# A change to a kernel

A Trainium2 kernel in raw Bass. Each change is traced through the code before it is run; then its result is given, and at the end why.

## The inputs

From the reference program:

~~~python
kernel_name = 'mk_adaln_d1_jaxref_r8_5e3a0b'
~~~

The reference program's inputs, by name, type and shape:

~~~text
L0_attn_x: float32 [4, 1024, 128]
L0_attn_W_q: float32 [128, 128]
L0_attn_W_k: float32 [128, 128]
L0_attn_W_v: float32 [128, 128]
L0_attn_W_o: float32 [128, 128]
L0_ffn_sg: float32 [352, 128]
L0_ffn_su: float32 [352, 128]
L0_ffn_sd: float32 [128, 352]
L0_ffn_rg: float32 [7, 352, 128]
L0_ffn_ru: float32 [7, 352, 128]
L0_ffn_rd: float32 [7, 128, 352]
L0_ffn_wr: float32 [7, 128]
L0_ffn_rb: float32 [7]
L0_c: float32 [4, 128]
L0_wmod: float32 [128, 768]
~~~

## The kernel

This version passes the check below. Parts that the changes do not touch are left out, as marked.

~~~python
from contextlib import ExitStack
import numpy as np
import concourse.bass as bass
from concourse import mybir
F32 = mybir.dt.float32
BF16 = mybir.dt.bfloat16
I32 = mybir.dt.int32
F32R = mybir.dt.float32r
ALU = mybir.AluOpType
ACT = mybir.ActivationFunctionType
AX = mybir.AxisListType
B, S, D = 4, 1024, 128
NH, DK = 16, 8
HQ = 4
NG = NH // HQ
NQ = B * NG
T = 128
TB = S // T
NT = B * TB
CH = 512
NP = 3
RUNS = ((0, NP), (0, 2), (0, 1))
KR = sum(b - a for a, b in RUNS) * DK
KM = KR + NP
HG = 64
HC = HQ // 2
VW = 32
NE, NI = 7, 352
# ... lines 29 to 33 left out
CG = CH // T
# ... lines 35 to 37 left out
GT = NT // GRP
GC = GB * S // CH
# ... lines 40 to 46 left out
for _name, _w in (("before", T), ("ones", T), ("steps", GT), ("tiles", STG), ("token", NT), ("pad", RW), ("spare", ST)):
# ... lines 48 to 50 left out
STEPS = [(c, k, max(0, k - CG * c) * T) for c in range(S // CH) for k in range(CG * (c + 1))]
NS = len(STEPS)
HEAD_BANKS = [
    [(0, 0, T, True), (2, 0, 3 * T, True)],
    [(1, 0, 2 * T, True), (5, CH, 2 * T, True)],
    [(3, 0, CH, True)],
    [(4, CH, T, True), (6, CH, 3 * T, True)],
    [(7, CH, CH, True)],
] + [[(q, 0, CH, False)] for q in range(CG, TB)]
assert TB == 2 * CG == 8 and sum(w for bank in HEAD_BANKS for _, _, w, _ in bank) == T * TB * (TB + 1) // 2
SLOTS = 3
STEP_COST = 60
RING = 3
def head_pieces(j):
    order = [("masked" if bank[0][3] else "plain", tuple((q, k0, w) for q, k0, w, _ in bank)) for bank in HEAD_BANKS]
    return [(kind, 2 * j + g, what) for kind, what in order for g in range(2)]
def piece_cost(kind, what):
    return sum(w + 70 for _, _, w in what)
def quad_pieces(n):
    near = [("max", n + 1) + x for x in head_pieces(1)] if n + 1 < NQ else []
    far = [("max", n + 2) + x for x in head_pieces(0)] if n + 2 < NQ else []
    whole = sum(piece_cost(k, w) for j in range(HC) for k, _, w in head_pieces(j))
    slots, total = [], 0
    for s, (_, _, q0) in enumerate(STEPS):
        for j in range(SLOTS):
            total += STEP_COST + CH - q0
            slots.append((total, s * SLOTS + j))
    plan, at = [], 0
    for k, (_, group, kind, h, what) in enumerate(near + far):
        slot = next((x for end, x in slots if at < end * whole / total), NS * SLOTS - 1)
        if near and k == len(near) + min(3, len(far)):
            plan.append((slot, "shift", n + 1, None, None))
        plan.append((slot, kind, group, h, what))
        at += piece_cost(kind, what)
    if near and not far:
        plan.append((8 * SLOTS, "shift", n + 1, None, None))
    units = {NQ - 2: range(4), NQ - 1: range(4, 2 * (B - 1))}.get(n, ())
    if units:
# ... lines 89 to 92 left out
        first = 3 * SLOTS if n == NQ - 2 else 2
        plan += [(first + k * (NS * SLOTS - first - 2) // len(order), kind, n, None, u)
                 for k, (kind, u) in enumerate(order)]
    out = []
    for x in range(NS * SLOTS):
        if x == 3 * SLOTS and n:
            out.append((x, "norm", n - 1, None, 1))
        if x == 7 * SLOTS:
            out.append((x, "norm", n, None, 0))
        out += [e for e in plan if e[0] == x]
    return out
def first_pieces():
    out = [(None, kind, 0, h, what) for j in range(HC) for kind, h, what in head_pieces(j)]
    out.append((None, "shift", 0, None, None))
    return out + [(None, kind, 1, h, what) for kind, h, what in head_pieces(0)]
RING_PIECES, RING_AT = [], {}
for _n, _pieces in [("first", first_pieces())] + [(n, quad_pieces(n)) for n in range(NQ)] + [("last", [(None, "norm", NQ - 1, None, 1)])]:
# ... lines 110 to 115 stand in the diff
                cos_d, sin_d, eye_d, tri_d, cst_d, ones_d, out_d):
    qs_d = nc.dram_tensor("q_parts_scratch", [NQ, NP, DK * HQ, S], BF16, kind="Internal").ap()
    ks_d = nc.dram_tensor("k_parts_scratch", [NQ, NP, DK * HQ, S], BF16, kind="Internal").ap()
    slot_d = nc.dram_tensor("slot_rows_scratch", [ST * T, RW], F32, kind="Internal").ap()
    y_d = nc.dram_tensor("routed_results_scratch", [TOP * B * S + ST * T, D], F32, kind="Internal").ap()
    ctx = ExitStack()
    with ctx:
        def sb(name, shape, dt=F32, at=None):
            return (at or ctx).enter_context(nc.sbuf_tensor(name, shape, dt))
        def sem(name):
            return ctx.enter_context(nc.semaphore(name))
# ... lines 127 to 143 left out
        o_quads = xn[:].rearrange("p t d -> p (t d)").rearrange("p (k n e) -> p k n e", k=TB, n=NQ)
        o_rows = xn[:].rearrange("p t d -> p (t d)").rearrange("p (k b d) -> p k b d", k=TB, b=B)
        stats = sb("stats", [T, NT, 6])
        mean = sb("mean", [T, NT])
        part_a = sb("part_a", [T, NT])
        part_b = sb("part_b", [T, NT])
        rstd = sb("rstd", [T, NT])
        rb = sb("rb", [128, NE])
        nbias = sb("nbias", [T, NT])
        oT = sb("oT", [D, 2, CH])
        wr = sb("wr", [D, NE])
        hT = sb("hT", [D, 2, CH])
        att = ExitStack()
        v_all = sb("v_all", [T, NQ, TB, HQ * DK], at=att)
        qa, ka = [None] * 3, [None] * 3
# ... lines 159 to 171 stand in the diff
        pre = ExitStack()
        wq = sb("wq", [D, 2, D], at=pre)
        wk = sb("wk", [D, 2, D], at=pre)
        wv = sb("wv", [D, D], at=pre)
        c_t = sb("c_t", [D, B], at=pre)
        c_s = sb("c_s", [D, B], at=pre)
        c_b = sb("c_b", [D, B, 128], at=pre)
        wmod = sb("wmod", [D, 6, D], at=pre)
        cos = sb("cos", [128, S], at=pre)
        sin = sb("sin", [128, S], at=pre)
        rot = sb("rot", [128, 2, 2, 2, CH], at=pre)
        qk_parts = sb("qk_parts", [128, 2, 2, NP, S], BF16, at=pre)
        pre.close()
        probs = [sb(f"probs{m}", [T, HQ, CH], at=att) for m in range(4)]
        ws_hi = sb("ws_hi", [D, 2, NI], F32R, at=att)
        ws_lo = sb("ws_lo", [D, 2, NI], F32R, at=att)
        w_raw = sb("w_raw", [D, 2, 2, NI], at=att)
        wds = sb("wds", [128, len(IC), D], at=att)
        wds_gated = sb("wds_gated", [128, B, len(IC), D], at=att)
        gtmp = outT
        att.close()
# ... lines 193 to 224 left out
        sgs = sb("sgs", [128, 3, CH], at=shared_only)
        hid = sb("hid", [128, 2, len(IC), CH], at=shared_only)
# ... lines 227 to 233 left out
        ps = ctx.enter_context(nc.psum_tensor("ps", [128, 8, CH], F32))
# ... lines 235 to 242 left out
        s_link = sem("s_link")
# ... lines 244 to 261 left out
        s_hT = sem("s_hT")
        s_qk = sem("s_qk")
        s_prod = sem("s_prod")
        s_sum = sem("s_sum")
        s_hi = sem("s_hi")
        s_rest = sem("s_rest")
        s_mid = sem("s_mid")
        s_v = sem("s_v")
        s_v_free = sem("s_v_free")
        s_parts = sem("s_parts")
        s_spill = [sem(f"s_spill{m}") for m in range(2)]
# ... lines 273 to 278 stand in the diff
        s_scores = sem("s_scores")
        s_exp = sem("s_exp")
        s_mask = sem("s_mask")
        s_pv = sem("s_pv")
        s_outT = sem("s_outT")
        s_v4 = sem("s_v4")
        s_ot = sem("s_ot")
        s_oT = sem("s_oT")
        s_proj = sem("s_proj")
        s_x2 = sem("s_x2")
        s_var2 = sem("s_var2")
# ... lines 290 to 305 left out
        s_silu = sem("s_silu")
        s_hid = sem("s_hid")
# ... lines 308 to 315 left out
        s_ws_lo = sem("s_ws_lo")
# ... lines 317 to 341 left out
        s_y_sum = sem("s_y_sum")
        s_res = sem("s_res")
        s_out = sem("s_out")
        block = ctx.enter_context(nc.Block())
        def quad(i, r):
            return 3 * i + r
        def third(i, r):
            return i + r // 3
        def ring_bank(x):
            return 5 + x % RING
        def ring_written(eng, x):
# ... lines 353 to 359 stand in the diff
                body((n - 1) // 3, (n - 1) % 3 + 1)
        def slot_steps(eng, first, last, body):
            for s in range(first, last + 1):
                body(0, s)
        def tile(i, r, lag):
            t = SU * i + (r - lag)
            if isinstance(t, int) and not 0 <= t < ST:
                return None
            return t, (r - lag) % SB, SU // SB * i + (r - lag) // SB
        FIRST_PART = (slice(0, TB), slice(TB, NT))
        TURN = (5, 6)
        GROUPED = 7
        PART = (slice(0, (B - 1) * TB), slice((B - 1) * TB, NT))
# ... lines 373 to 375 left out
        def needs(eng, semaphore, value):
            if not (isinstance(value, int) and value <= 0):
                eng.wait_ge(semaphore, value)
        @block.sync
        def _(sp):
            sp.dma_start(c_t[:], c_d).then_inc(s_c, 16)
            xv = x_d.rearrange("(t p) d -> p t d", p=T)
            for b in range(B):
                sp.dma_start(xs[:, b * TB:(b + 1) * TB, :], xv[:, b * TB:(b + 1) * TB, :]).then_inc(s_x[b], 16)
            for dst, src in ((wo[:], wo_d), (tri[:], tri_d), (wr[:], wr_d),
                             (rb[:], rb_d[0:1, :].to_broadcast((128, NE))), (cst[:], cst_d)):
                sp.dma_start(dst, src).then_inc(s_in, 16)
            for m in range(3):
                for g in range(2):
                    sp.dma_start(ka[m][g * HG + KR:g * HG + KM, :], ones_d.bitcast(BF16)).then_inc(s_ones, 16)
            def spill(b):
                for p, cut in enumerate((s_hi, s_mid, s_parts)):
                    for w, scr in enumerate((qs_d, ks_d)):
                        sp.wait_ge(cut, (b * 2 + 1) * 2 + w + 1)
                        at = NP - 1 - p if w else p
                        dst = scr[b * NG:(b + 1) * NG, at, :, :].rearrange("g r s -> r g s")
                        sp.dma_start(dst, qk_parts[:, b % 2, w, p, :]).then_inc(s_spill[b % 2], 16)
            def load_quad(i, r):
# ... lines 399 to 401 left out
                for g in range(2):
                    at = g * HG
                    for first, stop in RUNS:
                        rows_in = (stop - first) * DK
                        q0, k0 = first * DK, (NP - stop) * DK
                        dst_q = qa[m][at:at + rows_in, :].rearrange("r (j s) -> r j s", j=HC)
                        dst_k = ka[m][at:at + rows_in, :].rearrange("r (j s) -> r j s", j=HC)
                        sp.dma_start(dst_q, q[g, q0:q0 + rows_in, :, :]).then_inc(s_qk_in[m], 16)
                        sp.dma_start(dst_k, k[g, k0:k0 + rows_in, :, :]).then_inc(s_qk_in[m], 16)
                        at += rows_in
            def load_shift(i, r):
                m = r % 3
                sp.wait_ge(s_mparts, quad(i, r) + 1)
                for g in range(2):
                    for p in range(NP):
                        row = g * HG + KR + p
                        sp.dma_start(qa[m][row:row + 1, :].rearrange("o (a t) -> o a t", t=T),
                                     mparts[m][g * HC * TB:(g + 1) * HC * TB, p, :]).then_inc(s_m_in[m], 16)
            UNIT = 16 * 2 * NP
            for b in range(B):
                spill(b)
                if b < 2:
                    sp.wait_ge(s_spill[b % 2], UNIT)
                    load_quad(0, b)
            for m in range(2):
                sp.wait_ge(s_spill[m], B // 2 * UNIT)
            load_shift(0, 0)
            sp.dma_start(w_raw[:, 0, 0, :], sw_g_d[0, :, :]).then_inc(s_ws_in, 16)
            sp.dma_start(w_raw[:, 0, 1, :], sw_u_d[0, :, :]).then_inc(s_ws_in, 16)
            for c, (i0, w) in enumerate(IC):
                sp.dma_start(wds[0:w, c, :], sw_d_d[0, i0:i0 + w, :]).then_inc(s_wds, 16)
            def body(i, r):
                n = quad(i, r)
                if not (isinstance(i, int) and n + 2 >= NQ):
                    if not (isinstance(i, int) and n == 0):
                        sp.wait_ge(s_scores, n * (2 * NS))
                    load_quad(i, r + 2)
                if not (isinstance(i, int) and n + 1 >= NQ):
                    load_shift(i, r + 1)
                if isinstance(i, int) and n == NQ - 2:
                    pad0, _ = CST["pad"]
                    sp.wait_ge(s_in, 16 * 5)
                    sp.dma_start(slot_d.rearrange("(t p) c -> p t c", p=T),
                                 cst[:, pad0:pad0 + RW].unsqueeze(1).to_broadcast((T, ST, RW))).then_inc(s_pad_out, 16)
            quads(sp, body)
            def load_expert(e):
                if e == 0:
                    sp.wait_ge(s_ws_lo, 1)
                elif e >= 2:
                    sp.wait_ge(s_wlo, e - 1)
                sp.dma_start(w_raw[:, e % 2, 0, :], sw_g_d[1 + e, :, :]).then_inc(s_wraw[e % 2], 16)
# ... lines 453 to 459 stand in the diff
                load_expert(e)
            sp.wait_ge(s_scatter[0], 16 * TOP * GT)
            def load_rows(i, r):
                at = tile(i, r, -SB - 1)
                if at:
                    t, j, times = at
                    needs(sp, s_rowT, t - SB + 1)
                    needs(sp, s_meta, t - SB + 1)
                    sp.dma_start(srow[:, j, :], slot_d[bass.ds(t * T, T), :]).then_inc(s_srow[j], 16)
            stop = (ST - SB - 1) // SU
            second = (STG - SB - 1) // SU
            for s in range(-SB - 1, SU):
                load_rows(0, s)
            with sp.Fori(1, second) as i:
                for r in range(SU):
                    load_rows(i, r)
            sp.wait_ge(s_scatter[1], 16 * TOP * GT)
            with sp.Fori(second, stop) as i:
# ... lines 478 to 481 left out
            def read_results(g):
                for j in range(SB):
                    sp.wait_ge(s_y_out[j], 16 * ((STG * (g + 1) + SB - 1 - j) // SB))
                for n in range(g * GC, (g + 1) * GC):
                    for k in range(TOP):
                        sp.dma_start(y_in[k][:, n * CG:(n + 1) * CG, :], yv[k, :, n * CG:(n + 1) * CG, :]).then_inc(s_y_in[n], 16)
            def store(g):
                for n in range(g * GC, (g + 1) * GC):
                    sp.wait_ge(s_res, n + 1)
                    sp.dma_start(ov[:, n * CG:(n + 1) * CG, :], xs[:, n * CG:(n + 1) * CG, :]).then_inc(s_out, 16)
# ... lines 492 to 497 left out
            sp.wait_ge(s_out, 16 * NC)
        @block.gpsimd
        def _(pool):
# ... lines 501 to 506 left out
            def values(i, r):
                m = r % 3
                nc.gpsimd.tensor_copy(v4[m][:, :, :, 0:DK],
                                      v_all[:, bass.ds(quad(i, r), 1), :, :].rearrange("p n k (h d) -> p (n k) h d", h=HQ)
                                      ).then_inc(s_v4, 1)
            for n in range(2 * B):
                b, cols = n // 2, slice(n % 2 * CH, (n % 2 + 1) * CH)
                for w in range(2):
                    pool.wait_ge(s_mid, n * 2 + w + 1)
                    pool.sem_inc(s_seen_pool, 1)
                    nc.gpsimd.tensor_tensor(qk_parts[:, b % 2, w, 2, cols], rot[:, n % 2, w, 1, :], qk_parts[:, b % 2, w, 1, cols],
                                            ALU.subtract).then_inc(s_parts, 1)
            pool.wait_ge(s_v_free, 2 * B)
            values(0, 0)
            def gates():
                pool.wait_ge(s_raw, 4)
                pool.wait_ge(s_in, 16 * 5)
                for k, g in enumerate((gate_a, gate_b)):
                    row = g[:].rearrange("p b d -> p (b d)")
                    sign, mag = gtmp[:, 0, :], gtmp[:, 1, :]
                    nc.gpsimd.tensor_scalar(sign, row, 0.0, 2.0, ALU.is_ge, ALU.mult).then_inc(s_gsign, 1)
# ... lines 528 to 530 left out
                    nc.gpsimd.tensor_tensor(mag, row, sign, ALU.mult).then_inc(s_gmag, 1)
                    pool.wait_ge(s_gmag, 2 * k + 1)
                    nc.gpsimd.tensor_scalar(mag, mag, 0.25, None, ALU.max).then_inc(s_gmag, 1)
                    pool.wait_ge(s_gmag, 2 * k + 2)
                    nc.gpsimd.tensor_tensor(row, sign, mag, ALU.mult).then_inc(s_gates, 1)
                    pool.wait_ge(s_gates, k + 1)
                nc.gpsimd.tensor_scalar(mod2_rows[:, 1, :, :], mod2_rows[:, 1, :, :], 1.0, None, ALU.add).then_inc(s_gates, 1)
                nc.gpsimd.tensor_tensor(wo_gated[:], wo[:].unsqueeze(1).to_broadcast((D, B, D)), gate_a[:], ALU.mult).then_inc(s_wo, 1)
                pool.wait_ge(s_gates, 3)
            def shared_weights():
                pool.wait_ge(s_ws_hi, 1)
                nc.gpsimd.tensor_tensor(ws_lo[:], w_raw[:, 0, :, :], ws_hi[:].bitcast(F32), ALU.subtract).then_inc(s_ws_lo, 1)
                pool.wait_ge(s_wds, 16 * len(IC))
# ... lines 544 to 549 stand in the diff
                    if not (isinstance(i, int) and n == 0):
# ... lines 551 to 556 stand in the diff
                    pool.sem_inc(s_seen_pool, 1)
                    p = probs[s % 4][:, :, 0:T]
                    nc.gpsimd.affine_select(out=p, in_=p, compare_op=ALU.is_ge, fill=0.0, base=0,
                                            pattern=[[0, HQ], [1, T]], channel_multiplier=-1).then_inc(s_mask, 1)
# ... lines 561 to 566 stand in the diff
                                             rows[:, t, :], None).then_inc(s_scatter[t // GT], 16)
            def modulate_rows(n):
                b, ts = n * CG // TB, slice(n * CG, (n + 1) * CG)
                pool.wait_ge(s_tp2, n + 1)
                pool.sem_inc(s_seen_pool, 1)
                nc.gpsimd.tensor_tensor(rows[:, ts, 0:D], rows[:, ts, 0:D],
                                        mod2_rows[:, 1, b:b + 1, :].to_broadcast((T, CG, D)), ALU.mult).then_inc(s_scaled, 1)
                pool.wait_ge(s_scaled, n + 1)
                pool.sem_inc(s_seen_pool, 1)
                nc.gpsimd.tensor_tensor(rows[:, ts, 0:D], rows[:, ts, 0:D],
                                        mod2_rows[:, 0, b:b + 1, :].to_broadcast((T, CG, D)), ALU.add).then_inc(s_rows, 1)
# ... lines 578 to 595 left out
            def slot_step(i, r):
                at = tile(i, r, -2)
                if at:
# ... lines 599 to 604 left out
                    nc.gpsimd.tensor_tensor(s_dest[:, d:d + 1], srow[:, j, bass.ds(D + NE + e, 1)].bitcast(I32),
                                            cst[:, bass.ds(CST["spare"][0] + t, 1)].bitcast(I32), ALU.add).then_inc(s_meta, 1)
                at = tile(i, r, 3)
                if at:
# ... lines 609 to 611 left out
                    pool.sem_inc(s_seen_pool, 1)
# ... lines 613 to 630 left out
        def _(act):
# ... lines 632 to 640 left out
            for g, ts in enumerate(FIRST_PART):
# ... lines 642 to 644 left out
            def normalise1(n):
                act.wait_ge(s_rstd, 1)
                for t in range(n * CG, (n + 1) * CG):
                    last = nc.scalar.activation(xn[:, t, :], xs[:, t, :], ACT.Identity, scale=rstd[:, t:t + 1],
                                                bias=nbias[:, t:t + 1])
                last.then_inc(s_xn, 1)
            def modulate(n):
                b, u = n // 2, n % 2
                act.wait_ge(s_tp, n + 1)
                act.sem_inc(s_seen_act, 1)
                nc.scalar.activation(hT[:, u, :], ps[:, u, :], ACT.Identity, scale=mod1[:, 0, b:b + 1],
                                     bias=mod1[:, 1, b:b + 1]).then_inc(s_hT, 1)
            def project(n):
                b, u, cols = n // 2, n % 2, slice(n % 2 * CH, (n % 2 + 1) * CH)
                for w in range(2):
                    act.wait_ge(s_sum, n * 2 + w + 1)
                    nc.scalar.activation(qk_parts[:, b % 2, w, 0, cols], rot[:, u, w, 0, :], ACT.Copy).then_inc(s_hi, 1)
                for w in range(2):
                    act.wait_ge(s_rest, n * 2 + w + 1)
                    nc.scalar.activation(qk_parts[:, b % 2, w, 1, cols], rot[:, u, w, 1, :], ACT.Copy).then_inc(s_mid, 1)
                act.wait_ge(s_v, n + 1)
                act.sem_inc(s_seen_act, 1)
                nc.scalar.activation(
                    v_all[:, b * NG:(b + 1) * NG, u * CG:(u + 1) * CG, :].rearrange("p g j e -> p j g e"),
                    ps[:, 6 + u, :].rearrange("p (j g e) -> p j g e", j=CG, g=NG), ACT.Copy).then_inc(s_v_free, 1)
            modulate(0)
            modulate(1)
            normalise1(2)
            for n in range(2 * B):
                if n + 3 < 2 * B:
                    normalise1(n + 3)
                project(n)
                if n + 2 < 2 * B:
                    modulate(n + 2)
# ... lines 679 to 684 stand in the diff
                if n:
                    ring_written(act, RING_INDEX["norm", n - 1, None, c])
                nc.scalar.activation(outT[:, c, :], ps[:, 4, :], ACT.Copy).then_inc(s_outT, 1)
            def body(i, r):
                n = quad(i, r)
                first = isinstance(i, int) and n == 0
                for s, (c, k, q0) in enumerate(STEPS):
                    if not (first and s < 4):
                        act.wait_ge(s_pv, n * NS + s - 3)
                    for h in range(2):
# ... lines 695 to 700 stand in the diff
                        copy_out(i, r, 0)
# ... lines 702 to 707 stand in the diff
                act.wait_ge(s_var2, g + 1)
                nc.scalar.activation(rstd[:, ts], rstd[:, ts], ACT.Sqrt).then_inc(s_std2, 1)
            def normalise(n):
                act.wait_ge(s_rstd2, 1 if n * CG < PART[0].stop else 2)
                for t in range(n * CG, (n + 1) * CG):
                    last = nc.scalar.activation(rows[:, t, 0:D], xs[:, t, :], ACT.Identity, scale=rstd[:, t:t + 1],
                                                bias=nbias[:, t:t + 1])
                last.then_inc(s_xn2, 1)
            def modulate2(n):
                b, u = n * CG // TB, n % 2
                act.wait_ge(s_tp2, n + 1)
                needs(act, s_lg, n - 3)
                needs(act, s_split2, n - 3)
                act.sem_inc(s_seen_act, 1)
                nc.scalar.activation(turned(n), ps[:, TURN[u], :], ACT.Identity, scale=mod2[:, 0, b:b + 1],
                                     bias=mod2[:, 1, b:b + 1]).then_inc(s_hT2, 1)
                nc.scalar.activation(h2_hi[:, n * CH:(n + 1) * CH], ps[:, TURN[u], :], ACT.Identity,
                                     scale=mod2[:, 0, b:b + 1], bias=mod2[:, 1, b:b + 1]).then_inc(s_h2_hi, 1)
            def first_part(e):
                act.wait_ge(s_wraw[e % 2], 32 * (e // 2 + 1))
                nc.scalar.activation(w_hi[:, e, :, :], w_raw[:, e % 2, :, :], ACT.Copy).then_inc(s_whi, 1)
# ... lines 729 to 731 left out
            def silu(n):
                for c, (i0, w) in enumerate(IC):
# ... lines 734 to 740 left out
            for u in range(2):
                act.wait_ge(s_ot, u + 1)
                nc.scalar.activation(oT[:, u, :], ps[:, u, :], ACT.Copy).then_inc(s_oT, 1)
# ... lines 744 to 776 left out
            def slot_step(i, r):
                at = tile(i, r, -1)
                if at:
# ... lines 780 to 783 left out
                    nc.scalar.activation(h_hi[:, t2, :], ps[:, 0, 0:T], ACT.Copy).then_inc(s_h_hi, 1)
# ... lines 785 to 792 left out
                if at:
# ... lines 794 to 798 left out
                    act.sem_inc(s_seen_act, 1)
                    nc.scalar.activation(y_s[:, j, :], ps[:, 6, 0:D], ACT.Copy, scale=s_weight[:, bass.ds(t, 1)]).then_inc(s_y, 1)
                at = tile(i, r, 1)
                if at:
# ... lines 803 to 806 left out
                    nc.scalar.activation(hidT[:, t2, 0:2, :], ps[:, 5, 0:2 * T].rearrange("p (c t) -> p c t", c=2), ACT.Copy)
                    w = IC[2][1]
                    nc.scalar.activation(hidT[0:w, t2, 2, :], ps[0:w, 5, 2 * T:3 * T], ACT.Copy).then_inc(s_hidT, 1)
            slot_steps(act, -1, ST + 1, slot_step)
        @block.vector
        def _(dve):
            chain = [0]
            def link(ins):
                chain[0] += 1
                ins.then_inc(s_link, 1)
                dve.wait_ge(s_link, chain[0])
            V = nc.vector
            dve.sem_inc(s_prod, 2)
            dve.sem_inc(s_hT, 2)
# ... lines 821 to 824 left out
            def variance(ts, done):
                m0, q0, m1, q1 = stats[:, ts, 1], stats[:, ts, 2], stats[:, ts, 4], stats[:, ts, 5]
                link(V.drain())
                V.tensor_tensor(part_a[:, ts], m0, m1, ALU.subtract)
                V.tensor_tensor(part_b[:, ts], q0, q1, ALU.add)
                link(V.tensor_tensor(mean[:, ts], m0, m1, ALU.add))
                V.tensor_tensor(part_a[:, ts], part_a[:, ts], part_a[:, ts], ALU.mult)
                V.tensor_scalar(part_b[:, ts], part_b[:, ts], 1.0 / D, EPS, ALU.mult, ALU.add)
                link(V.tensor_scalar(mean[:, ts], mean[:, ts], 0.5, None, ALU.mult))
                V.scalar_tensor_tensor(rstd[:, ts], part_a[:, ts], 0.25, part_b[:, ts], ALU.mult, ALU.add).then_inc(done, 1)
# ... lines 835 to 838 left out
            def scale2(g):
# ... lines 840 to 842 left out
                V.scalar_tensor_tensor(nbias[:, ts], mean[:, ts], -1.0, rstd[:, ts], ALU.mult, ALU.mult).then_inc(s_rstd2, 1)
# ... lines 844 to 846 left out
            tile_stats(0, TB)
# ... lines 848 to 853 left out
            dve.sem_inc(s_mod, 1)
            scale1(0)
            for t in range(TB):
                last = V.tensor_scalar(xn[:, t, :], xs[:, t, :], mean[:, t:t + 1], rstd[:, t:t + 1], ALU.subtract, ALU.mult)
                if t % CG == CG - 1:
                    last.then_inc(s_xn, 1)
            for b in range(1, B):
                dve.wait_ge(s_x[b], 16)
                tile_stats(b * TB, TB)
            variance(FIRST_PART[1], s_var)
            scale1(1)
            V.scalar_tensor_tensor(nbias[:, TB:NT], mean[:, TB:NT], -1.0, rstd[:, TB:NT], ALU.mult, ALU.mult).then_inc(s_rstd, 1)
            dve.wait_ge(s_rope, 32)
            for n in range(2 * B):
                b, u, cols = n // 2, n % 2, slice(n % 2 * CH, (n % 2 + 1) * CH)
                if b >= 2 and u == 0:
                    dve.wait_ge(s_spill[b % 2], 16 * 2 * NP)
                ra = [rot[:, u, w, 0, :] for w in range(2)]
                rb_ = [rot[:, u, w, 1, :] for w in range(2)]
                def products(w):
# ... lines 874 to 876 left out
                    V.tensor_tensor(ra[w], ps[:, 2 + 2 * w, :], cos[:, cols], ALU.mult)
                    V.tensor_tensor(rb_[w], ps[:, 3 + 2 * w, :], sin[:, cols], ALU.mult).then_inc(s_prod, 1)
                def rotated(w):
                    dve.wait_ge(s_prod, n * 2 + w + 3)
                    V.tensor_tensor(ra[w], ra[w], rb_[w], ALU.add).then_inc(s_sum, 1)
                def rest(w):
                    dve.wait_ge(s_hi, n * 2 + w + 1)
                    V.tensor_tensor(rb_[w], ra[w], qk_parts[:, b % 2, w, 0, cols], ALU.subtract).then_inc(s_rest, 1)
                products(0)
                products(1)
                rotated(0)
# ... lines 888 to 906 stand in the diff
                    last = V.tensor_tensor_reduce(out=junk[:, bank - 5, at:at + w], in0=ps[:, bank, at:at + w],
                                                  in1=tri[:, CH - w:CH], scale=1.0, scalar=LOW, op0=ALU.add, op1=ALU.max,
                                                  accum_out=rowmax[m][:, h, q:q + 1])
                    at += w
                return last
            def full_max(m):
                V.tensor_tensor(rowmax[m][:, :, CG:TB], rowmax[m][:, :, CG:TB], leftmax[m][:], ALU.max).then_inc(s_rowmax, 1)
            dve.wait_ge(s_in, 16 * 5)
# ... lines 915 to 920 stand in the diff
                    dve.sem_inc(s_seen_dve, 1)
                    if kind == "masked":
                        last = masked_maxima(m, bank, row, what)
                    else:
                        q = what[0][0]
                        last = V.reduce_max(leftmax[m][:, row, q - CG:q - CG + 1], ps[:, bank, :], AX.X)
                    last.then_inc(s_ring_free, 1)
                    if x == LAST_MAX[n]:
                        ring_taken(dve, x)
                        full_max(m)
                elif kind == "turn":
                    V.tensor_copy(oT[:, what % 2, :], ps[:, bank, :]).then_inc(s_ring_free, 1)
                elif kind == "project":
                    xt = xs[:, what * CG:(what + 1) * CG, :]
# ... lines 935 to 943 stand in the diff
                    src = ps[:, bank, :].rearrange("p (j h w) -> p j h w", j=CG, h=HQ)
                    V.reciprocal(recip[:], src[:, :, :, DK]).then_inc(s_link, 1)
                    dve.wait_ge(s_link, chain[0] + 1)
                    dst = o_quads[:, c * CG:(c + 1) * CG, n:n + 1, :]
                    V.tensor_tensor(dst.rearrange("p j n (h d) -> p (j n) h d", h=HQ), src[:, :, :, 0:DK],
                                    recip[:].unsqueeze(3).to_broadcast((T, CG, HQ, DK)), ALU.mult).then_inc(s_ring_free, 1)
                    dve.sem_inc(s_link, 1)
                    chain[0] += 2
            for x in range(len(RING_PIECES) - 1):
                ring_item(x)
            variance(PART[0], s_var2)
            scale2(0)
            ring_taken(dve, len(RING_PIECES) - 2)
            ring_item(len(RING_PIECES) - 1)
# ... lines 958 to 968 left out
            def second2(n):
                cols = slice(n * CH, (n + 1) * CH)
                dve.wait_ge(s_h2_hi, n + 1)
                dve.sem_inc(s_seen_dve, 1)
                V.tensor_tensor(h2_lo[:, cols], turned(n), h2_hi[:, cols].bitcast(F32), ALU.subtract).then_inc(s_split2, 1)
# ... lines 974 to 982 left out
            def softmax_shift(g):
# ... lines 984 to 986 left out
                V.tensor_tensor(x, x, over(rsum[:], NE), ALU.subtract).then_inc(s_max7, 1)
            def softmax_scale(g):
# ... lines 989 to 992 left out
                link(V.tensor_tensor(x, x, over(rsum[:], NE), ALU.mult))
# ... lines 994 to 1009 left out
            def weights(g):
                x = prob[:, GTILES[g], :]
                link(V.tensor_tensor(x, x, sel[:, GTILES[g], :], ALU.mult))
                link(V.reduce_sum(rsum[:], x, AX.X))
                link(V.reciprocal(rsum[:], rsum[:]))
                V.tensor_tensor(rows[:, GTILES[g], D:D + NE], x, over(rsum[:], NE), ALU.mult)
                V.scalar_tensor_tensor(rows[:, GTILES[g], D + NE:RW], rank[:], float(B * S),
                                       over(table("token")[:, GTILES[g]], NE), ALU.mult, ALU.add)
# ... lines 1018 to 1029 left out
            def starts(g, incl):
# ... lines 1031 to 1041 left out
                link(V.tensor_tensor(tbase[:], end, tcount[:], ALU.subtract))
                link(V.tensor_scalar(tbase[:], tbase[:], float(T), float(g * STG * T), ALU.mult, ALU.add))
                return end
            def slots(g, incl):
                before = ps[:, GROUPED, 0:GT * NE].rearrange("p (t e) -> p t e", t=GT)
                link(V.tensor_tensor(tot[:], incl, tot[:], ALU.subtract))
                link(V.tensor_tensor(tot[:], tot[:], before, ALU.add))
                link(V.tensor_tensor(tot[:], tot[:], tbase[:].unsqueeze(1).to_broadcast((T, GT, NE)), ALU.add))
                link(V.tensor_tensor(rows[:, GTILES[g], D + NE:RW].bitcast(I32), rows[:, GTILES[g], D + NE:RW], tot[:], ALU.subtract))
                for k in range(TOP):
                    link(V.tensor_scalar(pick[:], rank[:], float(k), None, ALU.is_equal))
                    link(V.tensor_tensor(chosen[:], pick[:], tot[:], ALU.mult))
# ... lines 1054 to 1060 left out
            def modulate_rows(n):
                b, ts = n * CG // TB, chunk(n)
                dve.wait_ge(s_tp2, n + 1)
                dve.sem_inc(s_seen_dve, 1)
                link(V.tensor_tensor(rows[:, ts, 0:D], rows[:, ts, 0:D],
                                     mod2_rows[:, 1, b:b + 1, :].to_broadcast((T, CG, D)), ALU.mult))
                V.tensor_tensor(rows[:, ts, 0:D], rows[:, ts, 0:D],
                                mod2_rows[:, 0, b:b + 1, :].to_broadcast((T, CG, D)), ALU.add).then_inc(s_rows_second, 1)
            def hidden(n, c):
# ... lines 1070 to 1073 left out
                V.tensor_tensor(hid[0:w, n % 2, c, :], sgs[0:w, c, :], ps[0:w, 2 * (g % 2) + 1, :], ALU.mult).then_inc(s_hid, 1)
# ... lines 1075 to 1078 left out
            def second_part(e):
                dve.wait_ge(s_whi, e + 1)
                V.tensor_tensor(w_lo[:, e, :, :], w_raw[:, e % 2, :, :], w_hi[:, e, :, :].bitcast(F32),
                                ALU.subtract).then_inc(s_wlo, 1)
# ... lines 1083 to 1158 left out
            def combine(n, part):
                ts = chunk(n)
                if part == 0:
                    dve.wait_ge(s_y_in[n], 16 * TOP)
                    link(V.tensor_tensor(acc[:, n % 2, :, :], y_in[0][:, ts, :], y_in[1][:, ts, :], ALU.add))
                elif part == 1:
                    link(V.tensor_tensor(acc[:, n % 2, :, :], acc[:, n % 2, :, :],
                                         gate_b[:, n * CG // TB:n * CG // TB + 1, :].to_broadcast((T, CG, D)), ALU.mult))
# ... lines 1167 to 1169 left out
            def slot_step(i, r):
                at = tile(i, r, -1)
                if at:
# ... lines 1173 to 1175 left out
                    V.tensor_tensor(h_lo[:, t2, :], ps[:, 0, 0:T], h_hi[:, t2, :].bitcast(F32), ALU.subtract).then_inc(s_h_lo, 1)
                at = tile(i, r, 0)
                if at:
# ... lines 1179 to 1182 left out
                    V.tensor_tensor(hid_s[:, t2, :], sg[:, t2, :], ps[:, 2 + 2 * t2, 0:NI], ALU.mult).then_inc(s_shid, 1)
# ... lines 1184 to 1186 left out
            for n in range(GC, NC):
                b, ts = n // 2, chunk(n)
                dve.wait_ge(s_y_sum, n - GC + 1)
                link(V.tensor_tensor(acc[:, n % 2, :, :], y_in[0][:, ts, :], gate_b[:, b:b + 1, :].to_broadcast((T, CG, D)),
                                     ALU.mult))
                V.tensor_tensor(xs[:, ts, :], xs[:, ts, :], acc[:, n % 2, :, :], ALU.add).then_inc(s_res, 1)
        @block.tensor
        def _(pe):
# ... lines 1195 to 1197 left out
            for k, j in enumerate((0, 1, 3, 4)):
# ... lines 1199 to 1211 left out
            for n in range(2 * B):
                u = n % 2
                pe.wait_ge(s_hT, n + 3)
                for w, mat in enumerate((wq, wk)):
# ... lines 1216 to 1221 left out
                elif n >= 2:
# ... lines 1223 to 1230 left out
            for bank, j in enumerate((2, 5, 3, 4)):
                for b in range(B):
                    last = MM(ps[:, bank, b * D:(b + 1) * D], c_b[:, b, :], wmod[:, j, :], start=True, stop=True)
            last.then_inc(s_modps, 1)
            def row_scores(m, bank, kind, h, what):
# ... lines 1236 to 1238 left out
                for q, k0, w in parts:
                    last = MM(ps[:, bank, at:at + w], qa[m][g0:g0 + KR, c0 + q * T:c0 + (q + 1) * T],
# ... lines 1241 to 1243 left out
            def ring_write(x):
                _, kind, n, h, what = RING_PIECES[x]
                m, bank = n % 3, ring_bank(x)
                ring_taken(pe, x - RING)
                if h is not None:
                    if x == FIRST_MAX[n]:
                        pe.wait_ge(s_qk_in[m], (n // 3 + 1) * (2 * 2 * len(RUNS) * 16))
                    last = row_scores(m, bank, kind, h, what)
                elif kind == "turn":
                    b, u = what // 2, what % 2
                    for j in range(CG):
                        last = nc.tensor.transpose(ps[:, bank, j * T:(j + 1) * T], o_rows[:, u * CG + j, b, :], eye[:])
                elif kind == "project":
                    b, u = what // 2, what % 2
                    pe.wait_ge(s_wo, 1)
                    ring_taken(pe, RING_INDEX["turn", n, None, what])
                    for j in range(CG):
                        last = MM(ps[:, bank, j * D:(j + 1) * D], oT[:, u, j * T:(j + 1) * T], wo_gated[:, b, :],
                                  start=True, stop=True)
                elif kind == "shift":
                    pe.wait_ge(s_rowmax, n + 1)
                    last = nc.tensor.transpose(ps[0:HQ * TB, bank, 0:T],
                                               rowmax[m][:].rearrange("p h q -> p (h q)"), eye[:])
                else:
                    pe.wait_ge(s_outT, 2 * n + what + 1)
                    for j in range(CG):
                        last = nc.tensor.transpose(ps[:, bank, j * T:(j + 1) * T], outT[:, what, j * T:(j + 1) * T], eye[:])
# ... lines 1271 to 1275 left out
            def values_product(i, r, s):
# ... lines 1277 to 1286 left out
                for h in range(HQ):
                    last = MM(ps[VW * h:VW * (h + 1), 4, q0:CH], v4[m][:, k, h, :], probs[s % 4][:, h, 0:CH - q0],
                              start=(k == 0), stop=(k == CG * (c + 1) - 1))
                last.then_inc(s_pv, 1)
            def body(i, r):
                n, m = quad(i, r), r % 3
                first = isinstance(i, int) and n == 0
                pe.wait_ge(s_m_in[m], (third(i, r) + 1) * (16 * 2 * NP))
                todo, group = list(RING_AT[n]), [None]
                def ring_entries(slot):
                    while todo and RING_PIECES[todo[0]][0] <= slot:
                        h = RING_PIECES[todo[0]][3]
                        ring_write(todo.pop(0))
                        group[0] = h % 2 if h is not None else None
                for s, (c, kb, q0) in enumerate(STEPS):
                    for pair in range(HC):
                        if not (first and s == 0):
                            pe.wait_ge(s_exp, n * (2 * NS) + 2 * s + pair - 1)
                        for g in ((1, 0) if group[0] == 0 else (0, 1)):
                            at = pair * S
                            last = MM(ps[:, 2 * pair + g, q0:CH],
                                      ka[m][g * HG:g * HG + KM, at + kb * T:at + (kb + 1) * T],
                                      qa[m][g * HG:g * HG + KM, at + c * CH + q0:at + (c + 1) * CH], start=True, stop=True)
                            group[0] = g
                        last.then_inc(s_scores, 1)
                        ring_entries(s * SLOTS + pair)
                    if s >= 2:
                        values_product(i, r, s - 2)
                    elif not first:
                        values_product(i, r - 1, NS - 2 + s)
                    ring_entries(s * SLOTS + 2)
            pe.wait_ge(s_raw, 4)
            quads(pe, body)
# ... lines 1320 to 1326 stand in the diff
                    last = nc.tensor.transpose(ps[:, u, j * T:(j + 1) * T],
                                               o_rows[:, u * CG + j, b, :], eye[:])
                last.then_inc(s_ot, 1)
            def turn_normalised(n):
# ... lines 1331 to 1337 stand in the diff
                for j in range(CG):
                    last = nc.tensor.transpose(ps[:, TURN[u], j * T:(j + 1) * T], rows[:, n * CG + j, 0:D], eye[:])
                last.then_inc(s_tp2, 1)
            def router(n):
                pe.wait_ge(s_h2_hi, n + 1)
                for j in range(CG):
                    last = MM(ps[:, TURN[n % 2], j * NE:(j + 1) * NE], turned(n)[:, j * T:(j + 1) * T], wr[:], start=True, stop=True)
                last.then_inc(s_lg, 1)
            def counts(g):
                pe.wait_ge(s_sel, g + 1)
                needs(pe, s_slot, TOP * g)
                for name, at in (("before", 0), ("ones", 1)):
# ... lines 1350 to 1353 left out
            def gate_up(n, pieces=range(len(IC))):
                cols = slice(n * CH, (n + 1) * CH)
                for c in pieces:
# ... lines 1357 to 1360 left out
                    for g in range(2):
                        trio = ((ws_hi, h2_hi[:, cols]), (ws_lo, h2_hi[:, cols]), (ws_hi, h2_lo[:, cols]))
                        for k, (wt, ht) in enumerate(trio):
                            last = MM(ps[0:w, 2 * (at % 2) + g, :], wt[:, g, i0:i0 + w], ht, start=(k == 0), stop=(k == 2))
                    last.then_inc(s_gu, 1)
            def down(n):
                pe.wait_ge(s_hid, (n + 1) * len(IC))
                needs(pe, s_shared, n)
                for j in range(CG):
                    for c, (i0, w) in enumerate(IC):
                        last = MM(ps[:, 4, j * D:(j + 1) * D], hid[0:w, n % 2, c, j * T:(j + 1) * T],
                                  wds_gated[0:w, n * CG // TB, c, :], start=(c == 0), stop=(c == len(IC) - 1))
# ... lines 1373 to 1421 left out
            def expert_of(i, t, r):
                if r in known and r >= 0 and known[r][0] is i:
# ... lines 1424 to 1428 left out
            def slot_step(i, r):
# ... lines 1430 to 1437 left out
                if at:
# ... lines 1439 to 1443 left out
                    for k, (ht, wt) in enumerate(((h_hi, w_hi), (h_hi, w_lo), (h_lo, w_hi))):
# ... lines 1445 to 1449 left out
                if at:
# ... lines 1451 to 1455 left out
                    for c, (i0, w) in enumerate(IC):
# ... lines 1457 to 1460 left out
                if at:
# ... lines 1462 to 1464 left out
                    for c, (i0, w) in enumerate(IC):
# ... lines 1466 to 1469 left out
def kernel(L0_attn_x, L0_attn_W_q, L0_attn_W_k, L0_attn_W_v, L0_attn_W_o, L0_ffn_sg, L0_ffn_su, L0_ffn_sd,
# ... lines 1471 to 1473 left out
    def rows(w, swap):
        w = np.asarray(w).reshape(NG, HQ, DK, D)
# ... lines 1476 to 1482 left out
    dim = np.arange(D) // (HQ * NG)
    cos = np.cos(ang)[:, dim // 2].T
    sin = np.sin(ang)[:, dim // 2].T * np.where(dim % 2 == 0, -1.0, 1.0)[:, None]
    tri = np.zeros((T, CH), np.float32)
    tri[:, CH - T:] = np.where(np.arange(T)[None, :] > np.arange(T)[:, None], LOW, 0.0)
    cst = {"before": np.arange(T)[:, None] < np.arange(T)[None, :], "ones": np.ones((T, T)),
# ... lines 1489 to 1491 left out
           "spare": (np.arange(T)[:, None] + T * np.arange(ST)[None, :]).astype(np.int32).view(np.float32)}
# ... lines 1493 to 1495 left out
    vals = [
# ... lines 1497 to 1501 left out
        cos.astype(np.float32), sin.astype(np.float32), np.eye(128, dtype=np.float32), tri, cst,
        np.full((NP, HC * S // 2), 0x3F803F80, np.uint32).view(np.float32),
# ... lines 1504 to 1506 left out
    for name, a in zip(_INS, vals):
        a = np.ascontiguousarray(a)
        arrays[f"in_{name}"] = a
        args.append(nc.dram_tensor(f"in_{name}", a.shape, mybir.dt.from_np(a.dtype), kind="ExternalInput").ap())
    out = nc.dram_tensor("out", (B * S, D), F32, kind="ExternalOutput").ap()
# ... lines 1512 to 1514 left out
~~~

## The check

Each version is built for the chip and then run in the instruction-level simulator with its race detector on. The run must end, and the outputs must be finite and agree with the reference within bounds. A version can fail by a data race, a semaphore race, a deadlock, NaN or inf, wrong values, a read of memory that it has not written, or a refusal by the build. The simulator fills memory that was never written with NaN and refuses most reads of bytes that still belong to an earlier tile.

## Change 1, to the kernel above

~~~diff
--- before.py
+++ after.py
@@ -110,6 +110,9 @@
     RING_AT[_n] = range(len(RING_PIECES), len(RING_PIECES) + len(_pieces))
     RING_PIECES += _pieces
 RING_INDEX = {e[1:]: x for x, e in enumerate(RING_PIECES)}
+SHIFTS = [x for x, e in enumerate(RING_PIECES) if e[1] == "shift"]
+TAKEN = {x: (SHIFTS.index(x) if x in SHIFTS else x - sum(y < x for y in SHIFTS)) for x in range(len(RING_PIECES))}
+SHIFT_STEP = {RING_PIECES[x][2]: RING_PIECES[x][0] // SLOTS for x in SHIFTS if RING_PIECES[x][0] is not None}
 LAST_MAX = {n: max(x for x, e in enumerate(RING_PIECES) if e[2] == n and e[3] is not None) for n in range(NQ)}
 FIRST_MAX = {n: min(x for x, e in enumerate(RING_PIECES) if e[2] == n and e[3] is not None) for n in range(NQ)}
 def adaln_block(nc, x_d, wq_d, wk_d, wv_d, wo_d, sw_g_d, sw_u_d, sw_d_d, wr_d, rb_d, c_d, wmod_d,
@@ -159,13 +162,14 @@
         for m in (1, 2, 0):
             qa[m] = sb(f"qa{m}", [128, HC * S], BF16, at=att)
             ka[m] = sb(f"ka{m}", [128, HC * S], BF16, at=att)
-        sb("spare", [T, 6, 2 * CH], at=att)
+        sb("spare", [T, 12 * CH - T], at=att)
         v4 = [sb(f"v4_{m}", [T, TB, HQ, VW], at=att) for m in range(3)]
         tri = sb("tri", [T, CH], at=att)
         rowmax = [sb(f"rowmax{m}", [T, HQ, TB], at=att) for m in range(3)]
         leftmax = [sb(f"leftmax{m}", [T, HQ, TB - CG], at=att) for m in range(3)]
         mparts = [sb(f"mparts{m}", [HQ * TB, NP, T], BF16, at=att) for m in range(3)]
         mrest = sb("mrest", [HQ * TB, T], at=att)
+        mneg = sb("mneg", [HQ * TB, T], at=att)
         junk = sb("junk", [T, RING, CH], at=att)
         outT = sb("outT", [128, 2, CH], at=att)
         recip = sb("recip", [T, CG, HQ], at=att)
@@ -273,6 +277,9 @@
         s_qk_in = [sem(f"s_qk_in{m}") for m in range(3)]
         s_ring = sem("s_ring")
         s_ring_free = sem("s_ring_free")
+        s_shift_free = sem("s_shift_free")
+        s_mrest = sem("s_mrest")
+        s_mid_part = sem("s_mid_part")
         s_rowmax = sem("s_rowmax")
         s_mparts = sem("s_mparts")
         s_m_in = [sem(f"s_m_in{m}") for m in range(3)]
@@ -353,7 +360,7 @@
             eng.wait_ge(s_ring, x + 1)
         def ring_taken(eng, x):
             if x >= 0:
-                eng.wait_ge(s_ring_free, x + 1)
+                eng.wait_ge(s_shift_free if x in SHIFTS else s_ring_free, TAKEN[x] + 1)
         def quads(eng, body):
             body(0, 0)
             for n in range(1, NQ):
@@ -453,7 +460,7 @@
                 sp.dma_start(w_raw[:, e % 2, 1, :], sw_u_d[1 + e, :, :]).then_inc(s_wraw[e % 2], 16)
             load_expert(0)
             load_expert(1)
-            sp.wait_ge(s_ring_free, len(RING_PIECES))
+            sp.wait_ge(s_ring_free, len(RING_PIECES) - len(SHIFTS))
             for c, (i0, w) in enumerate(IC):
                 sp.dma_start(wd[0:w, :, c, :], sw_d_d[1:EX, i0:i0 + w, :].rearrange("e p h -> p e h")).then_inc(s_wd, 16)
             for e in range(2, NE):
@@ -544,6 +551,15 @@
                 for c, (i0, w) in enumerate(IC):
                     nc.gpsimd.tensor_tensor(wds_gated[0:w, :, c, :], wds[0:w, c:c + 1, :].to_broadcast((w, B, D)),
                                             gate_b[0:w, :, :], ALU.mult).then_inc(s_wds_gated, 1)
+            def shift_parts(n):
+                part = [mparts[n % 3][:, p, :] for p in range(NP)]
+                pool.wait_ge(s_shift_free, n + 1)
+                nc.gpsimd.tensor_tensor(mrest[:], mneg[:], part[0], ALU.subtract).then_inc(s_mrest, 1)
+                pool.wait_ge(s_mrest, n + 1)
+                nc.gpsimd.tensor_copy(part[1], mrest[:]).then_inc(s_mid_part, 1)
+                pool.wait_ge(s_mid_part, n + 1)
+                nc.gpsimd.tensor_tensor(part[2], mrest[:], part[1], ALU.subtract).then_inc(s_mparts, 1)
+                pool.wait_ge(s_mparts, n + 1)
             def body(i, r):
                 n = quad(i, r)
                 if not (isinstance(i, int) and n + 1 >= NQ):
@@ -551,6 +567,8 @@
                         pool.wait_ge(s_pv, n * NS - (NS - 1))
                     values(i, r + 1)
                 for s, (c, k, q0) in enumerate(STEPS):
+                    if n + 1 < NQ and s == SHIFT_STEP[n + 1]:
+                        shift_parts(n + 1)
                     if k < CG * c:
                         continue
                     pool.wait_ge(s_exp, n * (2 * NS) + 2 * (s + 1))
@@ -561,6 +579,7 @@
                 if isinstance(i, int) and n == 0:
                     shared_weights()
             gates()
+            shift_parts(0)
             quads(pool, body)
             def scatter(k, t):
                 nc.gpsimd.indirect_dma_start(slot_d, bass.IndirectOffsetOnAxis(ap=slot[:, k, t:t + 1], axis=0),
@@ -679,6 +698,14 @@
             act.wait_ge(s_modps, 1)
             for bank, dst in enumerate((gate_a[:], gate_b[:], mod2_rows[:, 0, :, :], mod2_rows[:, 1, :, :])):
                 nc.scalar.activation(dst, ps[:, bank, :].rearrange("p (b d) -> p b d", b=B), ACT.Copy).then_inc(s_raw, 1)
+            def shift_out(n):
+                x = RING_INDEX["shift", n, None, None]
+                neg = ps[0:HQ * TB, ring_bank(x), 0:T]
+                ring_written(act, x)
+                if n:
+                    act.wait_ge(s_mparts, n)
+                nc.scalar.activation(mneg[:], neg, ACT.Copy, scale=-1.0)
+                nc.scalar.activation(mparts[n % 3][:, 0, :], neg, ACT.Copy, scale=-1.0).then_inc(s_shift_free, 1)
             def copy_out(i, r, c):
                 n = quad(i, r)
                 act.wait_ge(s_pv, n * NS + CG + c * 2 * CG)
@@ -695,6 +722,8 @@
                         act.wait_ge(s_scores, n * (2 * NS) + 2 * s + h + 1)
                         nc.scalar.activation(probs[s % 4][:, 2 * h:2 * h + 2, 0:CH - q0], ps[:, 2 * h:2 * h + 2, q0:CH],
                                              ACT.Exp, scale=SCALE).then_inc(s_exp, 1)
+                    if n + 1 < NQ and s == SHIFT_STEP[n + 1]:
+                        shift_out(n + 1)
                     if s == 1 and not first:
                         copy_out(i, r - 1, 1)
                     if s == 5:
@@ -702,6 +731,7 @@
                     if s == 7 and first:
                         act.wait_ge(s_ws_in, 32)
                         nc.scalar.activation(ws_hi[:], w_raw[:, 0, :, :], ACT.Copy).then_inc(s_ws_hi, 1)
+            shift_out(0)
             quads(act, body)
             def deviation(g):
                 ts = PART[g]
@@ -888,19 +918,6 @@
                 rotated(1)
                 rest(0)
                 rest(1)
-            def shift_parts(m, bank):
-                before = chain[0]
-                part = [mparts[m][:, p, :] for p in range(NP)]
-                neg = ps[0:HQ * TB, bank, 0:T]
-                V.tensor_scalar(part[0], neg, -1.0, None, ALU.mult).then_inc(s_link, 1)
-                dve.wait_ge(s_link, before + 1)
-                V.scalar_tensor_tensor(mrest[:], neg, -1.0, part[0], ALU.mult, ALU.subtract).then_inc(s_link, 1)
-                dve.wait_ge(s_link, before + 2)
-                dve.sem_inc(s_ring_free, 1)
-                V.tensor_copy(part[1], mrest[:]).then_inc(s_link, 1)
-                dve.wait_ge(s_link, before + 3)
-                V.tensor_tensor(part[2], mrest[:], part[1], ALU.subtract).then_inc(s_mparts, 1)
-                chain[0] += 3
             def masked_maxima(m, bank, h, parts):
                 at = 0
                 for q, k0, w in parts:
@@ -915,6 +932,8 @@
             def ring_item(x):
                 _, kind, n, h, what = RING_PIECES[x]
                 m, bank = n % 3, ring_bank(x)
+                if kind == "shift":
+                    return
                 ring_written(dve, x)
                 if h is not None:
                     row = h % 2 * HC + h // 2
@@ -935,9 +954,7 @@
                     V.tensor_tensor(xt, xt, ps[:, bank, :].rearrange("p (j d) -> p j d", j=CG), ALU.add).then_inc(s_ring_free, 1)
                     ring_taken(dve, x)
                     tile_stats(what * CG, CG)
-                elif kind == "shift":
-                    shift_parts(m, bank)
-                else:
+                elif kind == "norm":
                     if RING_PIECES[x - 1][1] == "norm":
                         ring_taken(dve, x - 1)
                     c = what
@@ -1320,7 +1337,7 @@
             values_product(5, 0, NS - 2)
             values_product(5, 0, NS - 1)
             ring_write(RING_AT["last"][0])
-            pe.wait_ge(s_ring_free, len(RING_PIECES))
+            pe.wait_ge(s_ring_free, len(RING_PIECES) - len(SHIFTS))
             b = B - 1
             for u in range(2):
                 for j in range(CG):
@@ -1331,7 +1348,7 @@
                 u = n % 2
                 pe.wait_ge(s_xn2, n + 1)
                 if n < 2:
-                    pe.wait_ge(s_ring_free, len(RING_PIECES))
+                    pe.wait_ge(s_ring_free, len(RING_PIECES) - len(SHIFTS))
                 else:
                     pe.wait_ge(s_h2_hi, n - 1)
                     pe.wait_ge(s_lg_free, n - 1)
~~~

### Trace

1. The diff, hunk by hunk.
- Module level: `SHIFTS`, `TAKEN` and `SHIFT_STEP` index the ring pieces.
- Buffers: `spare` shrinks, and `mneg` [32,128] F32 is added after `mrest`.
- Semaphores: `s_shift_free`, `s_mrest` and `s_mid_part` are added.
- `ring_taken` picks a semaphore by piece kind; SP's wait before the `wd` loads drops the shift count.
- Pool: `shift_parts(n)` before the quads and at step `SHIFT_STEP[n + 1]`.
- ACT: `shift_out(n)` before the quads and at the same steps.
- DVE: `shift_parts` is removed and `ring_item` returns for a shift.
- PE: two waits on `s_ring_free` use `len(RING_PIECES) - len(SHIFTS)`.

2. Indices. Entries are (slot, kind, group, h, what), so `e[1] == "shift"` and `RING_PIECES[x][2]` is the quad. `RING_INDEX["shift", n, None, None]` matches `(x, "shift", n+1, None, None)`. Shift 0 has slot None and is left out of `SHIFT_STEP`; keys are 1 to 15, and both users test `n + 1 < NQ`. `quads` runs Python integers: n=1 gives (0,1), n=15 gives (4,3), so `quad` returns 15.

3. Counts. In `first_pieces` 36 pieces precede shift 0, so shift 0 is x=36. `TAKEN[35]`=35, `TAKEN[36]`=0, `TAKEN[37]`=36. DVE raises `s_ring_free` once per non-shift piece, in ring order; after x=37 the count is 37, which is what `ring_taken` of 37 asks. ACT raises `s_shift_free` once per shift, so shift n asks n+1. The final total is all pieces less 16 shifts, and SP and PE use it. Each semaphore is raised only by compute instructions of one engine, so no wait can be met by a different increment.

4. Space. `spare` goes from 6144 to 6016 fp32, 512 bytes less; `mneg` takes 128 fp32, 512 bytes. Everything from `junk` on, `pre` and `probs` included, keeps its address. `v4` through `mrest` move 512 bytes down. Could a later overlay, allocated after `att.close()`, meet one of them while live? The overlay lines are left out. `mparts`, `mrest` and `mneg` have their last use at shift 15, which PE waits for through `s_m_in` before quad 15's scores; nothing printed shows a collision.

5. ACT operands. Copy reads `neg`, PSUM partitions 0 to 31, with an immediate scale of -1.0, and writes SBUF fp32 and bf16. The Trainium skill lets ScalarE read PSUM, and its affine takes an immediate scale. Pool touches only `mneg`, `mrest` and `mparts`, all SBUF, so the rule against GpSimd in PSUM is kept. Mixed fp32 and bf16 subtracts stand in Pool's existing `s_parts` line too. The values match the old ones: part 0 = bf16(-max), rest = -max - part 0, part 1 = bf16(rest), part 2 = rest - part 1.

6. Who writes `mneg` before Pool reads it? ACT's first activation writes it and the second carries `.then_inc(s_shift_free, 1)`. The ScalarE queue is strict FIFO by the Trainium skill, and `normalise1` signals several activations by the last in the same way. Pool waits for n+1. Inside Pool each dependent pair is split: `s_mrest` before the copy, `s_mid_part` before the last subtract, `s_mparts` at the end. Consecutive Pool instructions thus always have their wait.

7. Reuse. `mneg` for n is overwritten after `act.wait_ge(s_mparts, n)`, by which Pool has finished shift n-1. `mrest` is rewritten only after Pool's own closing wait. `mparts[n % 3]` was read by the DMAs of quad n-3; PE waited on `s_m_in` for that quad before later matmuls, and ACT's `s_ring` wait on shift n follows those. Pool inherits this through `s_shift_free`. SP reads after `s_mparts`, which covers ACT's part 0 and Pool's parts 1 and 2.

8. PSUM bank reuse. Piece x+3 goes to the shift's bank after `ring_taken(pe, x)`, now on `s_shift_free`, raised after the second read; the first read precedes it in the FIFO. DVE skips the shift bank, so ACT is its only reader. Does DVE lose an order it needs? Before, it waited for `s_ring` at the shift before touching `rowmax` again. The next piece waits for `s_ring` >= x+2, which includes the transpose.

9. Norm pieces share `recip`, guarded by `ring_taken(dve, x - 1)` when adjacent. Could norm, shift, norm occur with the shift's old waits gone? Norms sit at slots 9 and 21, with max or unit pieces between them, and the last has its explicit `ring_taken`. `chain[0]` loses 3 increments along with exactly 3 `s_link` increments, so the chain stays in step.

10. Where the shift falls. A pair of heads costs 10896, so whole = 21792; slots total 3*(1520+2288+1520) = 15984, a ratio of 1.363. The shift stands at k=21, at = 10896+1956 = 12852. Slots 0 to 11 end near 6217 and each next adds 780; slot 20 ends near 13240. Step 6, third entry, followed by one piece in that slot. For n=14 it is slot 24, step 8, between pair 0 and pair 1.

11. Deadlock. ACT reaches `shift_out` after both exps of the step, needing pair 1's scores. At slot 20 both pairs are already issued. At slot 24 PE writes the shift, then one unit (units at 9, 12, 15, 18, 21, 24, 27, 30), then pair 1; x+3 comes later, so PE does not wait for `s_shift_free` before pair 1. The shift's own waits, `s_rowmax` and x-3, need DVE only. The slot-21 norm needs `copy_out` from step 5, already passed by ACT.

12. Pool blocking. At step 6 no mask is pending; masks are for steps 0 to 3 and 8 to 11. At n=14, step 8, Pool waits for ACT before masking step 8; PE needs that mask only for `values_product(8)` in step 10, beyond the shift. SP issues `load_quad(n+2)` before waiting in `load_shift(n+1)`, so the three far pieces ahead of the shift have data. `shift_out(0)` follows the `s_raw` copies, and Pool's `gates()` needs only those and loaded inputs, so shift 0 completes before quad 0's `s_m_in` wait.

13. Weighing. No step gives a certain fault. The riskiest new access is Pool's read of the single `mneg`, closed by `pool.wait_ge(s_shift_free, n + 1)` one way and `act.wait_ge(s_mparts, n)` the other. What remains open is the unseen overlay against the 512-byte move. The forecast is a pass.

Verdict before the run: it passes the check (chance of passing: 85 in 100).

### Result

The version passed the check. It also gave the right result on a Trainium2 chip.

## Why change 1 passed

A near version failed with a data race:

~~~text
RaceCondition: Single-core race (core 0)
WRITE(hid) without proper synchronization with prior op WRITE(w_raw) that updates s_wraw0 to 16, but this WRITE only waited on s_wraw0 >= 0. The prior op is SDMA packets on HWDGE queue of SP (qSPDynamicHW) engines 0,1,2,3,4,5,6,7,8,9,10,11,12,13,14,15 (#334 on engine 0).
Prior Instruction I-445 :  SP DMACopy wait:S[s_ws_lo]>=1 out=[dt.float32@w_raw_set:[[1408, 128], [1, 352]]] in=[dt.float32@in_gate_set+45056:[[352, 128], [1, 352]]] queue=qSPDynamicHW mode=Copy oob_is_err=True cce_op=AluOpType.bypass single_packet=False ant_dge_precooked=True  update:S[s_wraw0]+=16
[cut]
~~~

From that version to this one:

~~~diff
--- before.py
+++ after.py
@@ -163,4 +163,5 @@
             qa[m] = sb(f"qa{m}", [128, HC * S], BF16, at=att)
             ka[m] = sb(f"ka{m}", [128, HC * S], BF16, at=att)
+        sb("spare", [T, 12 * CH - T], at=att)
         v4 = [sb(f"v4_{m}", [T, TB, HQ, VW], at=att) for m in range(3)]
         tri = sb("tri", [T, CH], at=att)
~~~

The passing kernel already carried a dead block, `sb("spare", [T, 6, 2 * CH], at=att)`, 6144 fp32 per partition. It sits ahead of `v4`, `junk`, `probs`, `ws_hi`, `ws_lo` and `w_raw`, so it sets where they lie.

Change 1 adds `mneg`, 128 fp32 per partition, and cuts the block to `12 * CH - T`, 6016 fp32. The sum stays 6144, so `junk` and everything after it, `w_raw` included, keeps its place. Only `v4` to `mrest` move, 512 bytes down.

The near version differs only in lacking that line. From `v4` on, it lies 6016 * 4 = 24064 bytes lower. Its message names WRITE(hid) against the SP DMA I-445, which waits on `s_ws_lo` >= 1 and writes `w_raw`: the first transfer of `load_expert(0)`. The write of `hid` had waited only on `s_wraw0` >= 0. So `hid` and `w_raw` shared bytes there, and no wait of that write covers `s_wraw`. The message does not show the write's instruction; it is likely DVE's `V.tensor_tensor(hid[...])`. Where `hid` is placed is left out.

The rule comes from the message: a write over bytes that a DMA fills must be synchronized with that DMA's completion, for example by a wait for its increment. Separate addresses make the wait unnecessary here.

The new handoff holds by `pool.wait_ge(s_shift_free, n + 1)` and `act.wait_ge(s_mparts, n)`.

The trace in hindsight. The forecast was right. Step 4 decided the place where the near version broke: 512 bytes off `spare`, 512 added by `mneg`, so `w_raw` does not move. It treated this as a space account and did not single out `w_raw` against `hid`; step 13 ranked `mneg` as the riskiest access instead. Recounted and correct: 36 pieces before shift 0, 10896 and 21792, 15984, slot 20 and slot 24.

Step 4 asked only about `mparts`, `mrest` and `mneg`, though `v4`, `tri`, `rowmax` and `leftmax` move too. The overlay lines are left out, and the clean run settles that doubt. Step 11's unit slots rest on the left-out length of `order`. The run also settles the doubts over the semaphores and over blocking.

To carry over. When a buffer is added to a region that later buffers overlay, recompute the offsets of everything allocated after it, and treat an unused `spare` block as a line that keeps unsynchronised buffers such as `hid` and `w_raw` apart.
